# A change to a kernel

A Trainium2 kernel in raw Bass. Each change is traced through the code before it is run; then its result is given, and at the end why.

## The inputs

From the reference program:

~~~python
kernel_name = 'mk_hybrid_d1_jaxref_r8_f080b5'
_drawn_inputs = setup_inputs
def setup_inputs(seed: int=0):
    np.random.seed(seed)
    _w = jnp.asarray
    def _L0_attn_a_setup():
        import jax, jax.numpy as jnp
        import numpy as np
        EMB, KDIM, B, S = (128, 64, 8, 256)
        key = jax.random.key(seed)
        kx, kq, kk, kv1, kv2 = jax.random.split(key, 5)
        def xavier(k, shape):
            fan_in, fan_out = shape
            lim = (6.0 / (fan_in + fan_out)) ** 0.5
            return jax.random.uniform(k, shape, jnp.float32, -lim, lim)
        return {'x': jax.random.normal(kx, (B, S, EMB), jnp.float32), 'w_q': xavier(kq, (EMB, KDIM)), 'w_k': xavier(kk, (EMB, KDIM)), 'w_v1': xavier(kv1, (EMB, KDIM)), 'w_v2': xavier(kv2, (KDIM, EMB))}
    _L0_attn_a_in = _L0_attn_a_setup()
    def _L0_attn_b_setup():
        import math
        import jax, jax.numpy as jnp
        import numpy as np
        B, C, D = (4, 256, 128)
        DQ = DV = 64
        H = 16
        key = jax.random.key(seed)
        kx, kq, kk, kv, kw = jax.random.split(key, 5)
        x = jax.random.normal(kx, (B, C, D), dtype=jnp.float32)
        Q = jax.random.normal(kq, (DQ, D, H), dtype=jnp.float32) / math.sqrt(D)
        K = jax.random.normal(kk, (DQ, D, H), dtype=jnp.float32) / math.sqrt(D)
        V = jax.random.normal(kv, (DV, D, H), dtype=jnp.float32) / math.sqrt(D)
        W = jax.random.normal(kw, (D, DV, H), dtype=jnp.float32) / math.sqrt(DV)
        return {'x': x, 'Q': Q, 'K': K, 'V': V, 'W': W}
    _L0_attn_b_in = _L0_attn_b_setup()
    def _L0_ffn_setup():
        import jax, jax.numpy as jnp
        import numpy as np
        TOP_K = 2
        key = jax.random.key(seed)
        ks = jax.random.split(key, 5)
        B, S, D, H, E = (2, 256, 128, 352, 8)
        x = jax.random.normal(ks[0], (B, S, D), dtype=jnp.float32)
        Wg = jax.random.normal(ks[1], (E, D), dtype=jnp.float32) * 0.02
        W1 = jax.random.normal(ks[2], (E, H, D), dtype=jnp.float32) * 0.02
        W2 = jax.random.normal(ks[3], (E, H, D), dtype=jnp.float32) * 0.02
        W3 = jax.random.normal(ks[4], (E, D, H), dtype=jnp.float32) * 0.02
        return {'x': x, 'Wg': Wg, 'W1': W1, 'W2': W2, 'W3': W3}
    _L0_ffn_in = _L0_ffn_setup()
    _d = {'L0_attn_a_x': _L0_attn_a_in['x'], 'L0_attn_a_w_q': _L0_attn_a_in['w_q'], 'L0_attn_a_w_k': _L0_attn_a_in['w_k'], 'L0_attn_a_w_v1': _L0_attn_a_in['w_v1'], 'L0_attn_a_w_v2': _L0_attn_a_in['w_v2'], 'L0_attn_b_Q': _L0_attn_b_in['Q'], 'L0_attn_b_K': _L0_attn_b_in['K'], 'L0_attn_b_V': _L0_attn_b_in['V'], 'L0_attn_b_W': _L0_attn_b_in['W'], 'L0_ffn_Wg': _L0_ffn_in['Wg'], 'L0_ffn_W1': _L0_ffn_in['W1'], 'L0_ffn_W2': _L0_ffn_in['W2'], 'L0_ffn_W3': _L0_ffn_in['W3']}
    _x0 = _d['L0_attn_a_x']
    _d['L0_attn_a_x'] = jax.random.normal(jax.random.fold_in(jax.random.key(seed), 1), (8, 512, 128), dtype=_x0.dtype)
    del _x0
    return _d
def setup_inputs(seed=0):
    import zlib
    import numpy as np
    out = dict(_drawn_inputs(seed))
    spreads = {}
    factors = {'L0_attn_b_Q': 8.0,
     'L0_attn_b_K': 8.0,
     'L0_ffn_Wg': 7.452,
     'L0_ffn_W1': 6.702,
     'L0_ffn_W2': 6.659,
     'L0_ffn_W3': 6.679}
    for name, (base, spread) in spreads.items():
        noise = np.random.default_rng([zlib.crc32(name.encode()), seed]).standard_normal(out[name].shape)
        drawn = base * np.exp(spread * noise) if base else spread * noise
        out[name] = jnp.asarray(drawn.astype(out[name].dtype))
    for name, factor in factors.items():
        out[name] = (out[name] * factor).astype(out[name].dtype)
    return out
~~~

## The kernel

This version passes the check below. Parts that the changes do not touch are left out, as marked.

~~~python
import concourse.bass as bass
from concourse import mybir
from contextlib import ExitStack
F32 = mybir.dt.float32
F32R = mybir.dt.float32r
BF16 = mybir.dt.bfloat16
ALU = mybir.AluOpType
ACT = mybir.ActivationFunctionType
AX = mybir.AxisListType
P = 128
NB, T, D = 8, 512, 128
QT = T // P
KD = 64
NH = 16
NP = NH // 2
NE, EH = 8, 352
NC = 3
EC = NE * NC
LAST = EH - 2 * P
EHP = 2848
EPS = 1e-5
MASKED = -3.0e38
P_AT = [0, 128, 384, 768]
# ... lines 24 to 29 stand in the diff
    if not isinstance(value, int) or value > 0:
        eng.wait_ge(sem, value)
def wait_apart(nc, dve, g, sem, value):
    wait(dve, sem, value)
    if not isinstance(value, int):
        nc.vector.memset(g.unused[:], 0.0)
def tokens(b):
    return bass.ds(b * T, T)
def tile(b, t):
    return b * QT + t
def three_passes(nc, out, st, mv, start, stop):
    nc.tensor.matmul(out, st[0], mv[0], start=start, stop=False)
    nc.tensor.matmul(out, st[0], mv[1], start=False, stop=False)
    return nc.tensor.matmul(out, st[1], mv[0], start=False, stop=stop)
# ... lines 44 to 51 left out
class Norm:
    def __init__(self, nc, ctx, name, xn=None):
        sb = lambda n, s, d: ctx.enter_context(nc.sbuf_tensor(f"{name}_{n}", s, d))
        sem = lambda n: ctx.enter_context(nc.semaphore(f"{name}_{n}"))
        self.stats = sb("stats", [P, QT, 6], F32)
        self.mv = sb("mv", [P, QT, 2], F32)
        self.veps = sb("veps", [P, QT], F32)
        self.rstd = sb("rstd", [P, QT], F32)
        self.xn = sb("xn", [P, T], F32) if xn is None else xn
# ... lines 61 to 64 left out
        self.xn_done = sem("xn_done")
        self.xnt_full = sem("xnt_full")
        self.hi_done = sem("hi_done")
        self.lo_done = sem("lo_done")
def norm_stats(nc, dve, g, n, b):
    for t in range(QT):
        nc.vector.bn_stats(n.stats[:, t, :], g.x_tok[:, tile(b, t), :]).then_inc(n.stats_done, 1)
    wait(dve, n.rstd_done, b)
    wait_apart(nc, dve, g, n.stats_done, b * QT + QT)
    for t in range(QT):
        nc.vector.bn_aggr(n.mv[:, t, :], n.stats[:, t, :]).then_inc(n.mv_done, 1)
def norm_rstd(nc, pool, g, n, b):
    wait(pool, n.xn_done, b * QT)
    pool.wait_ge(n.mv_done, b * QT + QT)
# ... lines 79 to 88 stand in the diff
def norm_transpose(nc, pe, g, n, b, bank):
    pe.wait_ge(n.xn_done, b * QT + QT)
    for t in range(QT):
        last = nc.tensor.transpose(bank[:, t * P:t * P + P], n.xn[:, t * D:t * D + D], g.ident[:])
    last.then_inc(n.xnt_full, 1)
def norm_hi(nc, act, g, n, b, bank):
    act.wait_ge(n.xnt_full, b + 1)
    nc.scalar.activation(g.xn_hi[:, tokens(b)], bank[:], ACT.Copy).then_inc(n.hi_done, 1)
def norm_lo(nc, dve, g, n, b, bank):
    dve.wait_ge(n.hi_done, b + 1)
    nc.vector.tensor_tensor(g.xn_lo[:, tokens(b)], bank[:], g.xn_hi[:, tokens(b)].bitcast(F32),
                            ALU.subtract).then_inc(n.lo_done, 1)
def prepare(nc, g, ins):
    x, w_q, w_k, w_v1, w_v2, Q, K, V, W, Wg, W1, W2, W3 = ins
    with ExitStack() as ctx:
        sb = lambda n, s, d: ctx.enter_context(nc.sbuf_tensor(n, s, d))
        pb = lambda n: ctx.enter_context(nc.psum_tensor(n, [P, 512], F32))
# ... lines 106 to 115 left out
        bank = [pb(f"prep_bank{i}") for i in range(4)]
        x_in = [sem(f"x_in{b}") for b in range(NB)]
# ... lines 118 to 135 left out
        for i, (parts, scale) in enumerate(((g.b_q, 1.0 / 128), (g.b_k, 1.0), (g.b_v, 1.0))):
            raw = qkv_raw[i][:].rearrange("p q h -> p h q")
            hi, lo = (part[:].rearrange("p (h q) -> p h q", h=NH) for part in parts)
# ... lines 139 to 146 left out
        for c in range(0, EC, 4):
            at = [(c + k) // NC * EH + (c + k) % NC * P for k in range(4)]
# ... lines 149 to 201 left out
        def _(dve):
            dve.wait_ge(consts, 13)
            for i in range(4):
                raw, scale, hi, lo, loaded, count = direct[i]
# ... lines 206 to 220 left out
            for i in range(4, len(direct)):
                raw, scale, hi, lo, loaded, count = direct[i]
# ... lines 223 to 230 left out
        def _(act):
            act.wait_ge(consts, 13)
            for i in range(4):
                raw, scale, hi, lo, loaded, count = direct[i]
                act.wait_ge(loaded, count)
                nc.scalar.activation(hi, raw, ACT.Copy, scale=scale).then_inc(direct_hi, 1)
            with act.Fori(0, NB) as b:
                norm_hi(nc, act, g, n, b, norm_bank[0])
            for i in range(4, len(direct)):
                raw, scale, hi, lo, loaded, count = direct[i]
                act.wait_ge(loaded, count)
                nc.scalar.activation(hi, raw, ACT.Copy, scale=scale).then_inc(direct_hi, 1)
            for i, (tiles, loaded, count, hi, lo) in enumerate(groups):
                act.wait_ge(turned, i + 1)
                nc.scalar.activation(hi, bank[i % 4][:, 0:len(tiles) * tiles[0][2]], ACT.Copy).then_inc(turned_hi, 1)
        @block.tensor
        def _(pe):
# ... lines 248 to 252 left out
            for i, (tiles, loaded, count, hi, lo) in enumerate(groups):
                pe.wait_ge(loaded, count)
                wait(pe, turned_lo, i - 3)
                for k, (src, ident, width) in enumerate(tiles):
                    last = nc.tensor.transpose(bank[i % 4][:, k * width:k * width + width], src, ident)
                last.then_inc(turned, 1)
class Head:
    def __init__(self, nc, ctx, name, g, probs, v_cols):
        sb = lambda n, s, d: ctx.enter_context(nc.sbuf_tensor(f"{name}_{n}", s, d))
        pb = lambda n: ctx.enter_context(nc.psum_tensor(f"{name}_{n}", [P, 512], F32))
        sem = lambda n: ctx.enter_context(nc.semaphore(f"{name}_{n}"))
        self.ident, self.ident_bf, self.mask = g.ident, g.ident_bf, g.mask
        self.probs = [sb(f"probs{i}", [P, NPT], F32) for i in range(probs)]
        self.pt = (sb("pt_hi", [P, NPT], F32R), sb("pt_lo", [P, NPT], F32R))
        self.neg_max = sb("neg_max", [P, QT], F32)
        self.sums = sb("sums", [P, QT], F32)
        self.recip = sb("recip", [P, QT], F32)
        self.v = sb("v", [P, v_cols], F32R)
        self.y = sb("y", [P, T], F32)
# ... lines 272 to 282 stand in the diff
        self.s_full = sem("s_full")
        self.max_done = sem("max_done")
        self.exp_done = sem("exp_done")
        self.recip_done = sem("recip_done")
        self.probs_done = sem("probs_done")
        self.pv_full = sem("pv_full")
        self.low_done = sem("low_done")
        self.y_done = sem("y_done")
        self.y_hi_done = sem("y_hi_done")
        self.y_lo_done = sem("y_lo_done")
        self.z_full = sem("z_full")
        self.z_done = sem("z_done")
        self.zt_full = sem("zt_full")
        self.x_done = sem("x_done")
        self.x_cur_in = sem("x_cur_in")
def split_hi(nc, act, hd, r, n, dst, src=lambda bank: bank[:]):
    act.wait_ge(hd.filled, r + 1)
    nc.scalar.activation(dst, src(hd.ring[n % 3]), ACT.Copy).then_inc(hd.ring_hi, 1)
# ... lines 301 to 310 stand in the diff
                last = nc.tensor.transpose(hd.ring[(n + k) % 3][:, to:to + P],
                                           probs[:, P_AT[i] + j * P:P_AT[i] + j * P + P], hd.ident[:])
        last.then_inc(hd.filled, 1)
def head_transposed_hi(nc, act, hd, r, n):
    for k, (_, at, width) in enumerate(PT_BANKS):
        split_hi(nc, act, hd, r + k, n + k, hd.pt[0][:, at:at + width], lambda bank: bank[:, 0:width])
def head_transposed_lo(nc, dve, hd, r, n):
# ... lines 318 to 336 stand in the diff
    dve.wait_ge(hd.exp_done, u * QT + QT)
    wait(dve, hd.probs_done, u * QT)
    nc.vector.reciprocal(hd.recip[:], hd.sums[:]).then_inc(hd.recip_done, 1)
def head_probs(nc, pool, hd, u, probs):
    pool.wait_ge(hd.recip_done, u + 1)
    for i in range(QT):
        part = probs[:, P_AT[i]:P_AT[i] + (i + 1) * P]
        nc.gpsimd.tensor_tensor(part, part, hd.recip[:, i:i + 1].to_broadcast([P, (i + 1) * P]),
                                ALU.mult).then_inc(hd.probs_done, 1)
def head_pv(nc, pe, hd, u, r_end, v_at):
    pe.wait_ge(hd.ring_lo, r_end)
    wait(pe, hd.y_done, u)
    for j in range(QT):
        v = hd.v[:, v_at(j):v_at(j) + 2 * KD]
        for part in range(2):
            last = nc.tensor.matmul(hd.pv_bank[:, j * P:T], v, hd.pt[part][:, PT_AT[j]:PT_AT[j] + T - j * P],
                                    start=(j == 0 and part == 0), stop=(j == QT - 1 and part == 1))
    last.then_inc(hd.pv_full, 1)
def head_low(nc, act, hd, u, row, split):
    act.wait_ge(hd.pv_full, u + 1)
    wait(act, hd.y_lo_done, split)
    nc.scalar.activation(hd.y[row:row + KD, :], hd.pv_bank[KD:P, :], ACT.Copy).then_inc(hd.low_done, 1)
def head_y(nc, dve, hd, u, row):
    dve.wait_ge(hd.low_done, u + 1)
    y = hd.y[row:row + KD, :]
    nc.vector.tensor_tensor(y, hd.pv_bank[0:KD, :], y, ALU.add).then_inc(hd.y_done, 1)
def output_copy(nc, act, hd, b):
    act.wait_ge(hd.z_full, b + 1)
    nc.scalar.activation(hd.z[:], hd.z_bank[:], ACT.Copy).then_inc(hd.z_done, 1)
# ... lines 366 to 377 stand in the diff
    for part, src in zip(hd.x_cur, (g.xn_hi, g.xn_lo)):
        sp.dma_start(part[:].bitcast(F32), src[:, tokens(b)].bitcast(F32)).then_inc(hd.x_cur_in, 16)
def attention_a(nc, g):
    RA = 6
    with ExitStack() as ctx:
        hd = Head(nc, ctx, "a", g, 1, QT * 2 * KD)
        sb = lambda n, s, d: ctx.enter_context(nc.sbuf_tensor(n, s, d))
        n = Norm(nc, ctx, "n1", hd.z)
        q_stack = sb("q_stack", [P, T], F32R)
        k_twice = (sb("k_twice_hi", [P, T], F32R), sb("k_twice_lo", [P, T], F32R))
# ... lines 388 to 400 left out
        def _(sp):
            load_x_cur(sp, g, hd, 0)
            with sp.Fori(1, NB) as b:
                sp.wait_ge(hd.filled, t_at(b - 1) + 4)
                load_x_cur(sp, g, hd, b)
        @block.gpsimd
        def _(pool):
            def body(b):
                if live(b):
                    head_probs(nc, pool, hd, b, hd.probs[0])
                if live(b - 3):
                    norm_rstd(nc, pool, g, n, b - 3)
            steps(pool, body)
        @block.tensor
# ... lines 415 to 431 stand in the diff
                        last = three_passes(nc, hd.ring[2][:, t * KD:t * KD + KD],
                                            [x[:, t * P:t * P + P] for x in hd.x_cur],
                                            [g.a_wv1[0][:], g.a_wv1[1][:]], True, True)
                    last.then_inc(hd.filled, 1)
                if live(b):
                    for k, w in enumerate((g.a_wq, g.a_wk)):
                        wait(pe, hd.ring_lo, b * RA + k - 2)
                        three_passes(nc, hd.ring[k][:], [w[0][:], w[1][:]],
# ... lines 440 to 462 stand in the diff
                    head_transposed_hi(nc, act, hd, t_at(b - 1), 2)
                    split_hi(nc, act, hd, t_at(b - 1) + 3, 2, v_parts[0], v_bank)
                if live(b):
                    split_hi(nc, act, hd, b * RA, 0, q_stack[:])
                    split_hi(nc, act, hd, b * RA + 1, 1, k_twice[0][:])
                if live(b - 3):
                    output_copy(nc, act, hd, b - 3)
                if live(b - 2):
# ... lines 471 to 483 stand in the diff
                    head_transposed_lo(nc, dve, hd, t_at(b - 1), 2)
                    split_lo(nc, dve, hd, t_at(b - 1) + 3, 2, v_parts[1], v_parts[0], v_bank)
                if live(b):
                    dve.wait_ge(hd.ring_hi, b * RA + 1)
                    nc.vector.tensor_tensor(q_stack[KD:P, :], hd.ring[0][KD:P, :], q_stack[KD:P, :].bitcast(F32),
                                            ALU.subtract).then_inc(hd.ring_lo, 1)
                    split_lo(nc, dve, hd, b * RA + 1, 1, k_twice[1][:], k_twice[0][:])
                if live(b - 2):
                    dve.wait_ge(hd.y_hi_done, b - 1)
# ... lines 493 to 499 stand in the diff
                    norm_stats(nc, dve, g, n, b - 3)
                    norm_apply(nc, dve, g, n, b - 3)
            steps(dve, body)
def experts(nc, g, name, out=None):
    with ExitStack() as ctx:
        sb = lambda n, s, d: ctx.enter_context(nc.sbuf_tensor(f"{name}_{n}", s, d))
        pb = lambda n: ctx.enter_context(nc.psum_tensor(f"{name}_{n}", [P, 512], F32))
        sem = lambda n: ctx.enter_context(nc.semaphore(f"{name}_{n}"))
# ... lines 508 to 513 left out
        scores = sb("scores", [P, QT * NE], F32)
# ... lines 515 to 543 left out
        def _(pe):
            def turn(b, e):
# ... lines 546 to 551 left out
                for t in range(QT):
                    last = nc.tensor.transpose(turn_bank[:, t * P:t * P + P], y_sb[:, t * P:t * P + P], g.ident[:])
                last.then_inc(y_turned, 1)
            def body(b):
                for c in range(EC):
                    m = b * EC + c
                    e, k = divmod(c, NC)
                    if live(b):
                        mv = [x[:, tokens(b)] for x in (g.xn_hi, g.xn_lo)]
# ... lines 561 to 596 left out
            def body(b):
                for c in range(EC):
                    m = b * EC + c
                    if live(b):
                        act.wait_ge(gate_full, m + 1)
                        wait(act, hidden_done, m - 1)
                        nc.scalar.activation(act_gate[c % 2][:], gate_bank[c % 2][:], ACT.Silu).then_inc(silu_done, 1)
                        if c == 4:
                            act.wait_ge(sc_full, b + 1)
                            nc.scalar.activation(scores_t[:], turn_bank[:], ACT.Copy).then_inc(sc_copied, 1)
                    b1, c1 = lagging(b, c, 1)
                    if live(b1):
                        act.wait_ge(hidden_done, m)
                        wait(act, chunk_done, m - 3)
                        nc.scalar.activation(hidden_parts[c1 % 3][0][:], hidden[c1 % 2][:],
                                             ACT.Copy).then_inc(hi_done, 1)
                    b5, c5 = lagging(b, c, 5)
                    if c5 % NC == 0 and live(b5):
                        e5 = c5 // NC
                        act.wait_ge(chunk_done, b5 * EC + c5 + NC)
                        wait(act, y_turned, b5 * NE + e5)
                        nc.scalar.activation(y_sb[:], y_bank[e5 % 2][:], ACT.Copy).then_inc(y_copied, 1)
                    if out is None and c == 8 and live(b - 1):
                        norm_hi(nc, act, g, n, b - 1, turn_bank)
            each_sequence(act, body)
        @block.vector
        def _(dve):
# ... lines 624 to 655 left out
            def body(b):
                for c in range(EC):
                    m = b * EC + c
                    if live(b):
                        dve.wait_ge(up_full, m + 1)
                        dve.wait_ge(silu_done, m + 1)
                        wait(dve, lo_done, m - 1)
                        nc.vector.tensor_tensor(hidden[c % 2][:], act_gate[c % 2][:], up_bank[c % 2][:],
                                                ALU.mult).then_inc(hidden_done, 1)
                    b1, c1 = lagging(b, c, 1)
                    if live(b1):
                        dve.wait_ge(hi_done, m)
                        hi, lo = hidden_parts[c1 % 3]
# ... lines 669 to 691 left out
        def _(sp):
            if out is not None:
                with sp.Fori(0, NB) as b:
                    sp.wait_ge(added, b * NE + NE)
                    sp.dma_start(out[bass.ds(b * T, T), :].rearrange("(t p) d -> p t d", p=P),
                                 g.x_tok[:, bass.ds(b * QT, QT), :]).then_inc(stored, 16)
                sp.wait_ge(stored, NB * 16)
# ... lines 699 to 717 stand in the diff
        hd = Head(nc, ctx, "b", g, 2, 2 * VW)
        sb = lambda n, s, d: ctx.enter_context(nc.sbuf_tensor(n, s, d))
        n = Norm(nc, ctx, "n3", hd.z)
        q = (sb("q_hi", [P, T], F32R), sb("q_lo", [P, T], F32R))
# ... lines 722 to 890 stand in the diff
    with ExitStack() as ctx:
        sb = lambda n, s, d: ctx.enter_context(nc.sbuf_tensor(n, s, d))
        pair = lambda n, s: (sb(f"{n}_hi", s, F32R), sb(f"{n}_lo", s, F32R))
        g.x_tok = sb("x_tok", [P, NB * QT, D], F32)
        g.xn_hi, g.xn_lo = pair("xn", [P, NB * T])
        g.w1, g.w2 = pair("w1", [P, EHP]), pair("w2", [P, EHP])
        g.w3 = pair("w3", [P, EC * P])
        g.wg = pair("wg", [P, P])
        g.b_q, g.b_k, g.b_v = (pair(f"b_{c}", [P, NH * KD]) for c in "qkv")
        g.b_w = pair("b_w", [P, NP * P])
        g.ident = sb("ident", [P, P], F32)
        g.ident_bf = sb("ident_bf", [P, P], BF16)
        g.mask = sb("mask", [P, P], BF16)
        g.earlier = sb("earlier", [P, NE, NE], F32)
# ... lines 905 to 919 left out
def kernel(**inputs):
# ... lines 921 to 926 left out
    for name in _INS:
        a = _np.ascontiguousarray(inputs[name])
        arrays[f"in_{name}_dram"] = a
        args.append(nc.dram_tensor(f"in_{name}_dram", a.shape, _mybir.dt.from_np(a.dtype), kind="ExternalInput").ap())
# ... lines 931 to 934 left out
~~~

## The check

Each version is built for the chip and then run in the instruction-level simulator with its race detector on. The run must end, and the outputs must be finite and agree with the reference within bounds. A version can fail by a data race, a semaphore race, a deadlock, NaN or inf, wrong values, a read of memory that it has not written, or a refusal by the build. The simulator fills memory that was never written with NaN and refuses most reads of bytes that still belong to an earlier tile.

## Change 1, to the kernel above

~~~diff
--- before.py
+++ after.py
@@ -24,6 +24,8 @@
 PT_AT = {0: 0, 1: 512, 3: 896, 2: 1024}
 PT_BANKS = [((0,), 0, 512), ((1, 3), 512, 512), ((2,), 1024, 256)]
 NPT = 1280
+S_GROUPS = ((0, 1), (2,), (3,))
+S_AT = {0: (0, 0), 1: (0, P), 2: (1, 0), 3: (2, 0)}
 def live(b):
     return not isinstance(b, int) or 0 <= b < NB
 def wait(eng, sem, value):
@@ -79,10 +81,11 @@
     nc.gpsimd.tensor_tensor(n.veps[:], n.mv[:, :, 1], g.eps[:], ALU.add).then_inc(n.veps_done, 1)
     pool.wait_ge(n.veps_done, b + 1)
     nc.gpsimd.tensor_tensor(n.rstd[:], n.veps[:], g.minus_half[:], ALU.pow).then_inc(n.rstd_done, 1)
-def norm_apply(nc, dve, g, n, b):
+def norm_apply(nc, dve, g, n, b, xn_free=False):
     dve.wait_ge(n.rstd_done, b + 1)
     dve.wait_ge(n.mv_done, b * QT + QT)
-    wait(dve, n.xnt_full, b)
+    if not xn_free:
+        wait(dve, n.xnt_full, b)
     for t in range(QT):
         nc.vector.tensor_scalar(n.xn[:, t * D:t * D + D], g.x_tok[:, tile(b, t), :], n.mv[:, t, 0:1], n.rstd[:, t:t + 1],
                                 ALU.subtract, ALU.mult).then_inc(n.xn_done, 1)
@@ -272,11 +275,10 @@
         self.y_parts = (sb("y_hi", [P, T], F32R), sb("y_lo", [P, T], F32R))
         self.z = sb("z", [P, T], F32)
         self.x_cur = (sb("x_cur_hi", [P, T], F32R), sb("x_cur_lo", [P, T], F32R))
-        self.s_bank = [pb(f"s_bank{i}") for i in range(2)]
+        self.s_bank = [pb(f"s_bank{i}") for i in range(len(S_GROUPS))]
         self.ring = [pb(f"ring{i}") for i in range(3)]
         self.pv_bank = pb("pv_bank")
         self.z_bank = pb("z_bank")
-        self.aux_bank = pb("aux_bank")
         self.filled = sem("filled")
         self.ring_hi = sem("ring_hi")
         self.ring_lo = sem("ring_lo")
@@ -301,10 +303,10 @@
 def split_lo(nc, dve, hd, r, n, dst, hi, src=lambda bank: bank[:]):
     dve.wait_ge(hd.ring_hi, r + 1)
     nc.vector.tensor_tensor(dst, src(hd.ring[n % 3]), hi.bitcast(F32), ALU.subtract).then_inc(hd.ring_lo, 1)
-def head_transpose(nc, pe, hd, u, probs, r, n):
+def head_transpose(nc, pe, hd, u, probs, bank_free, n):
     pe.wait_ge(hd.probs_done, u * QT + QT)
     for k, (key_tiles, at, width) in enumerate(PT_BANKS):
-        wait(pe, hd.ring_lo, r + k - 2)
+        bank_free(k)
         for j in key_tiles:
             for i in range(j, QT):
                 to = PT_AT[j] - at + (i - j) * P
@@ -318,19 +320,24 @@
     for k, (_, at, width) in enumerate(PT_BANKS):
         split_lo(nc, dve, hd, r + k, n + k, hd.pt[1][:, at:at + width], hd.pt[0][:, at:at + width],
                  lambda bank: bank[:, 0:width])
+def s_tile(hd, i, at=0):
+    bank, col = S_AT[i]
+    return hd.s_bank[bank][:, col + at:col + (i + 1) * P]
+def s_free(pe, hd, u, group):
+    wait(pe, hd.exp_done, (u - 1) * QT + S_GROUPS[group][-1] + 1)
 def head_mask(nc, hd, i):
-    return nc.tensor.matmul(hd.s_bank[i % 2][:, i * P:i * P + P], hd.ident_bf[:], hd.mask[:],
-                            start=False, stop=True)
-def head_max(nc, dve, hd, u):
-    for i in range(QT):
-        dve.wait_ge(hd.s_full, u * QT + i + 1)
-        nc.vector.tensor_reduce(hd.neg_max[:, i:i + 1], hd.s_bank[i % 2][:, 0:(i + 1) * P], AX.X, ALU.max,
+    return nc.tensor.matmul(s_tile(hd, i, i * P), hd.ident_bf[:], hd.mask[:], start=False, stop=True)
+def head_max(nc, dve, hd, u, group):
+    dve.wait_ge(hd.s_full, u * len(S_GROUPS) + group + 1)
+    for i in S_GROUPS[group]:
+        nc.vector.tensor_reduce(hd.neg_max[:, i:i + 1], s_tile(hd, i), AX.X, ALU.max,
                                 negate=True).then_inc(hd.max_done, 1)
-def head_exp(nc, act, hd, u, probs):
-    wait(act, hd.recip_done, u)
-    for i in range(QT):
-        act.wait_ge(hd.max_done, u * QT + i + 1)
-        nc.scalar.activation(probs[:, P_AT[i]:P_AT[i] + (i + 1) * P], hd.s_bank[i % 2][:, 0:(i + 1) * P],
+def head_exp(nc, act, hd, u, group, probs):
+    if group == 0:
+        wait(act, hd.recip_done, u)
+    act.wait_ge(hd.max_done, u * QT + S_GROUPS[group][-1] + 1)
+    for i in S_GROUPS[group]:
+        nc.scalar.activation(probs[:, P_AT[i]:P_AT[i] + (i + 1) * P], s_tile(hd, i),
                              ACT.Exp, bias=hd.neg_max[:, i:i + 1],
                              accum_out=hd.sums[:, i:i + 1]).then_inc(hd.exp_done, 1)
 def head_recip(nc, dve, hd, u):
@@ -366,12 +373,12 @@
 def output_transpose(nc, pe, hd, b):
     pe.wait_ge(hd.z_done, b + 1)
     for t in range(QT):
-        last = nc.tensor.transpose(hd.aux_bank[:, t * P:t * P + P], hd.z[:, t * P:t * P + P], hd.ident[:])
+        last = nc.tensor.transpose(hd.z_bank[:, t * P:t * P + P], hd.z[:, t * P:t * P + P], hd.ident[:])
     last.then_inc(hd.zt_full, 1)
 def output_add(nc, dve, g, hd, b):
     dve.wait_ge(hd.zt_full, b + 1)
     rows = g.x_tok[:, bass.ds(b * QT, QT), :]
-    nc.vector.tensor_tensor(rows, rows, hd.aux_bank[:].rearrange("p (t d) -> p t d", t=QT),
+    nc.vector.tensor_tensor(rows, rows, hd.z_bank[:].rearrange("p (t d) -> p t d", t=QT),
                             ALU.add).then_inc(hd.x_done, 1)
     wait_apart(nc, dve, g, hd.x_done, b + 1)
 def load_x_cur(sp, g, hd, b):
@@ -415,17 +422,12 @@
         def _(pe):
             def body(b):
                 if live(b - 4):
-                    norm_transpose(nc, pe, g, n, b - 4, hd.aux_bank)
-                if live(b - 3):
-                    pe.wait_ge(hd.y_lo_done, b - 2)
-                    wait(pe, hd.z_done, b - 3)
-                    three_passes(nc, hd.z_bank[:], [w[:] for w in g.a_wv2], [y[0:KD, :] for y in hd.y_parts],
-                                 True, True).then_inc(hd.z_full, 1)
+                    norm_transpose(nc, pe, g, n, b - 4, hd.z_bank)
                 if live(b - 2):
                     head_pv(nc, pe, hd, b - 2, t_at(b - 2) + 4, lambda j: j * 2 * KD)
                 if live(b - 1):
                     r = t_at(b - 1)
-                    head_transpose(nc, pe, hd, b - 1, hd.probs[0], r, 2)
+                    head_transpose(nc, pe, hd, b - 1, hd.probs[0], lambda k: pe.wait_ge(hd.ring_lo, r + k - 2), 2)
                     pe.wait_ge(hd.ring_lo, r + 1)
                     pe.wait_ge(hd.x_cur_in, b * 32)
                     for t in range(QT):
@@ -440,23 +442,28 @@
                                      [x[:, tokens(b)] for x in (g.xn_hi, g.xn_lo)], True,
                                      True).then_inc(hd.filled, 1)
                 if live(b - 3):
+                    pe.wait_ge(hd.y_lo_done, b - 2)
                     wait(pe, n.lo_done, b - 3)
-                    output_transpose(nc, pe, hd, b - 3)
+                    three_passes(nc, hd.z_bank[:], [w[:] for w in g.a_wv2], [y[0:KD, :] for y in hd.y_parts],
+                                 True, True).then_inc(hd.z_full, 1)
                 if live(b):
                     pe.wait_ge(hd.ring_lo, b * RA + 2)
-                    for i in range(QT):
-                        wait(pe, hd.exp_done, b * QT + i - 1)
-                        keys = (i + 1) * P
-                        for part in range(2):
-                            nc.tensor.matmul(hd.s_bank[i % 2][:, 0:keys], q_stack[:, i * P:i * P + P],
-                                             k_twice[part][:, 0:keys], start=(part == 0), stop=False)
-                        head_mask(nc, hd, i).then_inc(hd.s_full, 1)
+                    for group, tiles in enumerate(S_GROUPS):
+                        s_free(pe, hd, b, group)
+                        for i in tiles:
+                            for part in range(2):
+                                nc.tensor.matmul(s_tile(hd, i), q_stack[:, i * P:i * P + P],
+                                                 k_twice[part][:, 0:(i + 1) * P], start=(part == 0), stop=False)
+                            last = head_mask(nc, hd, i)
+                        last.then_inc(hd.s_full, 1)
+                if live(b - 3):
+                    output_transpose(nc, pe, hd, b - 3)
             steps(pe, body)
         @block.scalar
         def _(act):
             def body(b):
                 if live(b - 4):
-                    norm_hi(nc, act, g, n, b - 4, hd.aux_bank)
+                    norm_hi(nc, act, g, n, b - 4, hd.z_bank)
                 if live(b - 2):
                     head_low(nc, act, hd, b - 2, 0, b - 2)
                 if live(b - 1):
@@ -471,13 +478,14 @@
                     act.wait_ge(hd.y_done, b - 1)
                     nc.scalar.activation(hd.y_parts[0][0:KD, :], hd.y[0:KD, :], ACT.Copy).then_inc(hd.y_hi_done, 1)
                 if live(b):
-                    head_exp(nc, act, hd, b, hd.probs[0])
+                    for group in range(len(S_GROUPS)):
+                        head_exp(nc, act, hd, b, group, hd.probs[0])
             steps(act, body)
         @block.vector
         def _(dve):
             def body(b):
                 if live(b - 4):
-                    norm_lo(nc, dve, g, n, b - 4, hd.aux_bank)
+                    norm_lo(nc, dve, g, n, b - 4, hd.z_bank)
                 if live(b - 2):
                     head_y(nc, dve, hd, b - 2, 0)
                 if live(b - 1):
@@ -493,7 +501,8 @@
                     nc.vector.tensor_tensor(hd.y_parts[1][0:KD, :], hd.y[0:KD, :], hd.y_parts[0][0:KD, :].bitcast(F32),
                                             ALU.subtract).then_inc(hd.y_lo_done, 1)
                 if live(b):
-                    head_max(nc, dve, hd, b)
+                    for group in range(len(S_GROUPS)):
+                        head_max(nc, dve, hd, b, group)
                     head_recip(nc, dve, hd, b)
                 if live(b - 3):
                     output_add(nc, dve, g, hd, b - 3)
@@ -699,19 +708,22 @@
 def attention_b(nc, g):
     VQ = 4
     VW = QT * VQ * 2 * KD
-    turn_at, qk_at, v_at, at = [], {}, {}, 0
-    for h in range(NH):
-        if h % 2 and h < NH - 1:
-            qk_at[(h + 1) // 2] = at
+    NORM = 7
+    NORM_BANKS = ((0, 2), (2, 3), (3, 4))
+    slots = [NH - 1, *range(NH - 1)]
+    turn_at, qk_at, v_at, at = {}, {}, {}, 0
+    for h in slots:
+        if h % 2:
+            qk_at[(h + 1) // 2 % NP] = at
             at += 2
-        turn_at.append(at)
+        turn_at[h] = at
         at += 3
-        if h == 0:
-            qk_at[0] = at
-            at += 2
         if h % VQ == 0:
             v_at[h // VQ] = at
             at += 2
+        if h == NORM:
+            norm_at = at
+            at += len(NORM_BANKS)
     RB = at
     assert RB % 3 == 0
     with ExitStack() as ctx:
@@ -722,169 +734,190 @@
         k = (sb("k_hi", [P, T], F32R), sb("k_lo", [P, T], F32R))
         block = ctx.enter_context(nc.Block())
         def entry(b, at):
-            return b * RB - 3 + at
+            if isinstance(b, int) and b == 0:
+                return at - sum(3 for gone in (turn_at[NH - 1], turn_at[0], norm_at) if at > gone)
+            if isinstance(b, int) and b == NB:
+                kept = (turn_at[NH - 1], turn_at[0], norm_at)
+                return NB * RB - 9 + sum(min(3, at - k) for k in kept if at > k)
+            return b * RB - 9 + at
+        def bank_free(pe, b, at):
+            wait(pe, hd.ring_lo, entry(b, at) - (0 if isinstance(b, int) and b == NB else 2))
         def v_parts(quarter, i):
             v = hd.v[:, quarter % 2 * VW + i * VW // 2:quarter % 2 * VW + (i + 1) * VW // 2]
             v = v.rearrange("p (h c) -> p h c", c=2 * KD)
             return v[:, :, 0:KD], v[:, :, KD:2 * KD], lambda bank: bank[:].rearrange("p (h c) -> p h c", c=KD)
         def head_at(b, h, lag):
-            return (b, h - lag) if h >= lag else (b - 1, h - lag + NH)
+            b, h = (b, h - lag) if h >= lag else (b - 1, h - lag + NH)
+            return b, h, b * NH + h
+        def norm_xn(part, b, tiles):
+            return part[:, bass.ds(b * T + tiles[0] * P, (tiles[1] - tiles[0]) * P)]
+        def norm_width(tiles):
+            return lambda bank: bank[:, 0:(tiles[1] - tiles[0]) * P]
         @block.sync
         def _(sp):
             load_x_cur(sp, g, hd, 0)
             with sp.Fori(1, NB) as b:
-                sp.wait_ge(hd.filled, entry(b - 1, qk_at[NP - 1] + 2))
+                sp.wait_ge(hd.filled, entry(b - 1, v_at[NH // VQ - 1] + 2))
                 load_x_cur(sp, g, hd, b)
         @block.gpsimd
         def _(pool):
-            def body(b):
-                for h in range(NH):
+            def body(step):
+                for h in slots:
+                    b = step - 1 if h == NH - 1 else step
+                    if live(b - 1) and h == 4:
+                        norm_rstd(nc, pool, g, n, b - 1)
                     if live(b):
                         head_probs(nc, pool, hd, b * NH + h, hd.probs[h % 2])
-                    if live(b - 1) and h == 3:
-                        norm_rstd(nc, pool, g, n, b - 1)
             each_sequence(pool, body)
         @block.tensor
         def _(pe):
-            def project(b, p):
+            def project(step, b, p):
                 for i, w in enumerate((g.b_q, g.b_k)):
-                    r = entry(b, qk_at[p] + i)
-                    wait(pe, hd.ring_lo, r - 2)
-                    three_passes(nc, hd.ring[(qk_at[p] + i) % 3][:], [v[:, p * P:p * P + P] for v in w],
-                                 [x[:] for x in hd.x_cur], True, True).then_inc(hd.filled, 1)
+                    at = qk_at[p] + i
+                    bank_free(pe, step, at)
+                    three_passes(nc, hd.ring[at % 3][:], [v[:, p * P:p * P + P] for v in w],
+                                 [x[:, tokens(b)] for x in (g.xn_hi, g.xn_lo)], True, True).then_inc(hd.filled, 1)
             def values(b, quarter):
+                if quarter == 0:
+                    pe.wait_ge(hd.x_cur_in, b * 32 + 32)
                 cols = slice(quarter * VQ * KD, (quarter + 1) * VQ * KD)
                 for i in range(2):
-                    r = entry(b, v_at[quarter] + i)
-                    wait(pe, hd.ring_lo, r - 2)
+                    at = v_at[quarter] + i
+                    bank_free(pe, b, at)
                     for j in range(2):
                         t = 2 * i + j
-                        last = three_passes(nc, hd.ring[(v_at[quarter] + i) % 3][:, j * VQ * KD:(j + 1) * VQ * KD],
+                        last = three_passes(nc, hd.ring[at % 3][:, j * VQ * KD:(j + 1) * VQ * KD],
                                             [x[:, t * P:t * P + P] for x in hd.x_cur],
                                             [v[:, cols] for v in g.b_v], True, True)
                     last.then_inc(hd.filled, 1)
-            def scores(b, h):
-                if h % 2 == 0:
-                    pe.wait_ge(hd.ring_lo, entry(b, qk_at[h // 2] + 2))
+            def scores(step, b, h, group):
+                if h % 2 == 0 and group == 0:
+                    pe.wait_ge(hd.ring_lo, entry(step, qk_at[h // 2] + 2))
                 rows = slice(h % 2 * KD, h % 2 * KD + KD)
-                for i in range(QT):
-                    wait(pe, hd.exp_done, (b * NH + h) * QT + i - 1)
-                    keys = (i + 1) * P
+                s_free(pe, hd, b * NH + h, group)
+                for i in S_GROUPS[group]:
                     st = [v[rows, i * P:i * P + P] for v in q]
-                    mv = [v[rows, 0:keys] for v in k]
-                    three_passes(nc, hd.s_bank[i % 2][:, 0:keys], st, mv, True, False)
-                    head_mask(nc, hd, i).then_inc(hd.s_full, 1)
-            def body(b):
-                for h in range(NH):
-                    u = b * NH + h
-                    b2, h2 = head_at(b, h, 2)
-                    b1, h1 = head_at(b, h, 1)
-                    if live(b) and h:
-                        scores(b, h)
-                    if live(b) and h % 2 and h < NH - 1:
-                        project(b, (h + 1) // 2)
+                    mv = [v[rows, 0:(i + 1) * P] for v in k]
+                    three_passes(nc, s_tile(hd, i), st, mv, True, False)
+                    last = head_mask(nc, hd, i)
+                last.then_inc(hd.s_full, 1)
+            def head_products(step, b, h, u):
+                made_in = turn_at[(h + 1) % NH]
+                made = entry(step - 1 if h == NH - 3 else step, made_in + 3)
+                v0 = h // VQ % 2 * VW + h % VQ * 2 * KD
+                head_pv(nc, pe, hd, u, made, lambda j: v0 + j * VQ * 2 * KD)
+            def output(b, p):
+                pe.wait_ge(hd.y_lo_done, b * NP + p + 1)
+                if p == 0:
+                    wait(pe, hd.x_done, b)
+                last = three_passes(nc, hd.z_bank[:], [w[:, p * P:p * P + P] for w in g.b_w],
+                                    [y[:] for y in hd.y_parts], p == 0, p == NP - 1)
+                if p == NP - 1:
+                    last.then_inc(hd.z_full, 1)
+            def norm_turned(b):
+                pe.wait_ge(n.xn_done, b * QT + QT)
+                for k, tiles in enumerate(NORM_BANKS):
+                    bank_free(pe, b + 1, norm_at + k)
+                    for t in range(*tiles):
+                        last = nc.tensor.transpose(hd.ring[(norm_at + k) % 3][:, (t - tiles[0]) * P:(t - tiles[0] + 1) * P],
+                                                   n.xn[:, t * D:t * D + D], g.ident[:])
+                    last.then_inc(hd.filled, 1)
+            def body(step):
+                for h in slots:
+                    b = step - 1 if h == NH - 1 else step
+                    b1, h1, u1 = head_at(b, h, 1)
+                    b2, h2, u2 = head_at(b, h, 2)
+                    b4, h4, u4 = head_at(b, h, 4)
+                    if live(b):
+                        for group in range(3):
+                            scores(step, b, h, group)
+                    if h % 2 and live(step):
+                        project(step, step, (h + 1) // 2 % NP)
                     if live(b2):
-                        v0 = h2 // VQ % 2 * VW + h2 % VQ * 2 * KD
-                        r_end = entry(b, turn_at[h - 1] + 3) if h else entry(b - 1, turn_at[NH - 1] + 3)
-                        head_pv(nc, pe, hd, u - 2, r_end, lambda j: v0 + j * VQ * 2 * KD)
+                        head_products(step, b2, h2, u2)
                     if live(b1):
-                        head_transpose(nc, pe, hd, u - 1, hd.probs[h1 % 2], entry(b, turn_at[h]), turn_at[h])
-                    if live(b) and h == 0:
-                        pe.wait_ge(hd.x_cur_in, b * 32 + 32)
-                        project(b, 0)
+                        head_turned = turn_at[h]
+                        head_transpose(nc, pe, hd, u1, hd.probs[h1 % 2], lambda k: bank_free(pe, step, head_turned + k),
+                                       head_turned)
+                    if live(b - 1) and h == 3:
+                        output_transpose(nc, pe, hd, b - 1)
                     if live(b) and h % VQ == 0:
                         values(b, h // VQ)
-                    b4, h4 = head_at(b, h, 4)
-                    if h4 % 2 == 0 and live(b4):
-                        p = h4 // 2
-                        pe.wait_ge(hd.y_lo_done, b4 * NP + p + 1)
-                        if p == 0:
-                            wait(pe, hd.z_done, b4)
-                        last = three_passes(nc, hd.z_bank[:], [w[:, p * P:p * P + P] for w in g.b_w],
-                                            [y[:] for y in hd.y_parts], p == 0, p == NP - 1)
-                        if p == NP - 1:
-                            last.then_inc(hd.z_full, 1)
-                    if live(b) and h == 0:
-                        scores(b, 0)
-                    if live(b - 1) and h == 3:
-                        output_transpose(nc, pe, hd, b - 1)
-                    if live(b - 1) and h == 6:
-                        norm_transpose(nc, pe, g, n, b - 1, hd.aux_bank)
+                    if live(b4) and h4 % 2 == 0:
+                        output(b4, h4 // 2)
+                    if live(b - 1) and h == NORM:
+                        norm_turned(b - 1)
             each_sequence(pe, body)
         @block.scalar
         def _(act):
-            def project_hi(b, p):
-                for i, v in enumerate((q, k)):
-                    split_hi(nc, act, hd, entry(b, qk_at[p] + i), qk_at[p] + i, v[0][:])
-            def body(b):
-                for h in range(NH):
-                    u = b * NH + h
-                    b3, h3 = head_at(b, h, 3)
-                    if live(b) and h:
-                        head_exp(nc, act, hd, u, hd.probs[h % 2])
-                    if live(b) and h % 2 and h < NH - 1:
-                        project_hi(b, (h + 1) // 2)
-                    b2, h2 = head_at(b, h, 2)
+            def body(step):
+                for h in slots:
+                    b = step - 1 if h == NH - 1 else step
+                    b2, h2, u2 = head_at(b, h, 2)
+                    b3, h3, u3 = head_at(b, h, 3)
+                    if live(b):
+                        for group in range(3):
+                            head_exp(nc, act, hd, b * NH + h, group, hd.probs[h % 2])
+                    if h % 2 and live(step):
+                        at = qk_at[(h + 1) // 2 % NP]
+                        for i, v in enumerate((q, k)):
+                            split_hi(nc, act, hd, entry(step, at + i), at + i, v[0][:])
                     if live(b2):
-                        head_low(nc, act, hd, u - 2, h2 % 2 * KD, b2 * NP + h2 // 2)
+                        head_low(nc, act, hd, u2, h2 % 2 * KD, b2 * NP + h2 // 2)
+                    if live(b - 1) and h == 3:
+                        output_copy(nc, act, hd, b - 1)
                     if live(head_at(b, h, 1)[0]):
-                        head_transposed_hi(nc, act, hd, entry(b, turn_at[h]), turn_at[h])
-                    if live(b) and h == 0:
-                        project_hi(b, 0)
+                        head_transposed_hi(nc, act, hd, entry(step, turn_at[h]), turn_at[h])
                     if live(b) and h % VQ == 0:
                         for i in range(2):
                             hi, lo, bank = v_parts(h // VQ, i)
-                            split_hi(nc, act, hd, entry(b, v_at[h // VQ] + i), v_at[h // VQ] + i, hi, bank)
-                    if h3 % 2 == 0 and live(b3):
-                        act.wait_ge(hd.y_done, u - 1)
+                            split_hi(nc, act, hd, entry(step, v_at[h // VQ] + i), v_at[h // VQ] + i, hi, bank)
+                    if live(b3) and h3 % 2 == 0:
+                        act.wait_ge(hd.y_done, u2 + 1)
                         nc.scalar.activation(hd.y_parts[0][:], hd.y[:], ACT.Copy).then_inc(hd.y_hi_done, 1)
-                    if live(b) and h == 0:
-                        head_exp(nc, act, hd, u, hd.probs[0])
-                    if live(b - 1) and h == 2:
-                        output_copy(nc, act, hd, b - 1)
-                    if live(b - 1) and h == 6:
-                        norm_hi(nc, act, g, n, b - 1, hd.aux_bank)
+                    if live(b - 1) and h == NORM:
+                        for k_, tiles in enumerate(NORM_BANKS):
+                            split_hi(nc, act, hd, entry(step, norm_at + k_), norm_at + k_,
+                                     norm_xn(g.xn_hi, b - 1, tiles), norm_width(tiles))
             each_sequence(act, body)
         @block.vector
         def _(dve):
-            def project_lo(b, p):
-                for i, v in enumerate((q, k)):
-                    split_lo(nc, dve, hd, entry(b, qk_at[p] + i), qk_at[p] + i, v[1][:], v[0][:])
-            def body(b):
-                for h in range(NH):
+            def body(step):
+                for h in slots:
+                    b = step - 1 if h == NH - 1 else step
                     u = b * NH + h
-                    b3, h3 = head_at(b, h, 3)
-                    b2, h2 = head_at(b, h, 2)
-                    if live(b) and h:
-                        head_max(nc, dve, hd, u)
-                    if live(b) and h % 2 and h < NH - 1:
-                        project_lo(b, (h + 1) // 2)
+                    b2, h2, u2 = head_at(b, h, 2)
+                    b3, h3, u3 = head_at(b, h, 3)
+                    if live(b):
+                        for group in range(3):
+                            head_max(nc, dve, hd, u, group)
+                    if h % 2 and live(step):
+                        at = qk_at[(h + 1) // 2 % NP]
+                        for i, v in enumerate((q, k)):
+                            split_lo(nc, dve, hd, entry(step, at + i), at + i, v[1][:], v[0][:])
+                    if live(b):
+                        head_recip(nc, dve, hd, u)
                     if live(b2):
-                        head_y(nc, dve, hd, u - 2, h2 % 2 * KD)
-                    if live(b) and h:
-                        head_recip(nc, dve, hd, u)
+                        head_y(nc, dve, hd, u2, h2 % 2 * KD)
                     if live(head_at(b, h, 1)[0]):
-                        head_transposed_lo(nc, dve, hd, entry(b, turn_at[h]), turn_at[h])
-                    if live(b) and h == 0:
-                        project_lo(b, 0)
+                        head_transposed_lo(nc, dve, hd, entry(step, turn_at[h]), turn_at[h])
                     if live(b) and h % VQ == 0:
                         for i in range(2):
                             hi, lo, bank = v_parts(h // VQ, i)
-                            split_lo(nc, dve, hd, entry(b, v_at[h // VQ] + i), v_at[h // VQ] + i, lo, hi, bank)
-                    if h3 % 2 == 0 and live(b3):
+                            split_lo(nc, dve, hd, entry(step, v_at[h // VQ] + i), v_at[h // VQ] + i, lo, hi, bank)
+                    if live(b3) and h3 % 2 == 0:
                         dve.wait_ge(hd.y_hi_done, b3 * NP + h3 // 2 + 1)
                         nc.vector.tensor_tensor(hd.y_parts[1][:], hd.y[:], hd.y_parts[0][:].bitcast(F32),
                                                 ALU.subtract).then_inc(hd.y_lo_done, 1)
-                    if live(b) and h == 0:
-                        head_max(nc, dve, hd, u)
-                        head_recip(nc, dve, hd, u)
                     if live(b - 1) and h == 3:
                         output_add(nc, dve, g, hd, b - 1)
                         norm_stats(nc, dve, g, n, b - 1)
                     if live(b - 1) and h == 5:
-                        norm_apply(nc, dve, g, n, b - 1)
-                    if live(b - 1) and h == 6:
-                        norm_lo(nc, dve, g, n, b - 1, hd.aux_bank)
+                        norm_apply(nc, dve, g, n, b - 1, xn_free=True)
+                    if live(b - 1) and h == NORM:
+                        for k_, tiles in enumerate(NORM_BANKS):
+                            split_lo(nc, dve, hd, entry(step, norm_at + k_), norm_at + k_, norm_xn(g.xn_lo, b - 1, tiles),
+                                     norm_xn(g.xn_hi, b - 1, tiles), norm_width(tiles))
             each_sequence(dve, body)
 def build(nc, ins, out):
     g = Shared()
~~~

### Trace

1. Hunks in order.
 - `S_GROUPS`, `S_AT`: score tiles 0 and 1 share bank 0, tile 2 has bank 1, tile 3 has bank 2.
 - `norm_apply`: `xn_free` drops the `xnt_full` wait.
 - `Head`: three `s_bank`, no `aux_bank`.
 - `head_transpose`: the bank wait becomes a callback.
 - `s_tile`, `s_free`, `head_mask`, `head_max`, `head_exp`: per group; `s_full` counts 3 per unit.
 - `output_transpose`, `output_add`: `z_bank` instead of `aux_bank`.
 - `attention_a`: the `z_bank` product moves after the projections, the output transpose after the scores.
 - `attention_b`: slot order 15, 0..14; new ring table, `entry` and `bank_free`; `project` reads `g.xn_*`; the norm goes through the ring; `output` waits on `x_done`.

2. PSUM space: 3 + 3 + 1 + 1 = 8 banks, which is what the Trainium skill's PSUM page gives per partition. SBUF does not change in the diff.

3. Score tiles. Tile 0 is columns 0:128, tile 1 is 128:384 with its mask at 256:384, tile 2 is 0:384 with its mask at 256:384, tile 3 is 0:512. Does tile 1's `start` harm tile 0 in the shared bank? The PSUM page says that a first matmul clears bits over the bank, not data. Tile 0's mask matmul is issued earlier and matmuls complete in order, so nothing more accumulates on tile 0. Closed.

4. Score reuse. `s_free` waits `exp_done` >= (u-1)*4 + 2, +3, +4 for groups 0, 1, 2: the last reader of each bank in unit u-1. `neg_max` columns 0 and 1 are rewritten only after `s_full` of group 0, hence after exps 0 and 1 of u-1; columns 2 and 3 likewise. Do ACT and DVE meet in bank 0? `head_exp` waits `max_done` for the group's last tile, so both reductions are finished. `sums` is guarded by the `recip_done` wait at group 0, and later groups follow on the same queue.

5. `attention_a`, `z_bank`. In step b PE runs `norm_transpose(b-4)`, which waits `xn_done`. That follows `output_add(b-4)` on DVE through `x_done`, the stats and the apply, so the bank is free. The product for b-3 waits `n.lo_done` >= b-3, which is `norm_lo(b-4)`; that in turn waited for `hi_done`, so both readers are gone. `output_copy(b-3)` waits `z_full`; `output_transpose` waits `z_done` before overwriting; `output_add` waits `zt_full`. At b=3 the `lo_done` value is 0 and skipped, with no earlier user.

6. Deadlock there? The product needs `y_lo_done` >= b-2, made in step b-1. ACT reaches `output_copy` after the q and k splits, whose fills PE issues before the product. ACT's exps come after the copy, and PE's scores before the output transpose. No cycle. `y_parts` is rewritten by ACT only after `output_copy` waited `z_full`, so PE has read it. `hd.z` as `xn` is rewritten after `norm_hi(b-4)` waited `xnt_full`.

7. The callback in `attention_a` uses `pe.wait_ge` directly, without the skip for non-positive integers. `t_at` is left out. The bank numbers (q, k in ring 0, 1; turn from 2) and `RA` = 6 suggest `t_at(0)` = 2, which gives values 0, 1, 2. A wait for 0 is met at once, as in a documented loop that waits for `i*32` from i=0. Harmless.

8. Ring table of `attention_b`: `qk_at` = 0, 10, 18, 28, 36, 49, 57, 67; turns 15:2, 0:5, 1:12, 2:15, 3:20, 4:23, 5:30, 6:33, 7:38, 8:44, 9:51, 10:54, 11:59, 12:62, 13:69, 14:72; `v_at` 8, 26, 47, 65; `norm_at` 41. `RB` = 75, divisible by 3. PE fills, ACT splits and DVE subtracts run qk, turn, values, norm in every slot, the same order.

9. Entry numbers. Step 0 lacks turn 15, turn 0 and the norm: 66 fills. `entry(0, 8)` = 2 after qk 0 and 1; `entry(0, 10)` = 4; `entry(0, 44)` = 35. The missing pieces are threes, so bank = at % 3 still rotates. Step 1 starts at 66. After steps 1 to 7 there are 66 + 525 = 591 fills. Step 8: turn 15 at 591, turn 0 at 594, norm at 597.

10. Does step 8 break the rotation? Entry 590 was at 74, bank 2; entry 591 is at 2, also bank 2. A wait of entry-2 would be too weak, but `bank_free` subtracts 0 when b is `NB`, so it waits for 591 `ring_lo` counts. For k=1, `entry(8, 3)` = 592 waits on bank k=0 being drained; `filled` is incremented per bank, so ACT and DVE can do that. Closed.

11. PV operands. Head 13 runs in slot 15 and was turned in slot 14 of the prior step: `entry(step-1, 75)`, 66 for step 1 either as an integer or by the linear form. Head 14: `entry(step, 5)`, 594 at step 8. Head 15: `entry(8, 8)` = 597. All match. `pt` is overwritten by splits that wait for transposes issued after the PV matmuls.

12. q and k. Slot 15 of a step scores head 15 of step-1, then projects pair 0 of the current step; ACT overwrites q only after that fill, which follows the scores in PE order. `scores` for h=0 waits `entry(step, 2)`, 2 at step 0. The projection reads `g.xn_*` tokens(step); the norm writes tokens(step-1), disjoint. Step 0 tokens are complete from earlier blocks.

13. `x_cur`: sync waits `filled` >= `entry(b-1, 67)`, 58 for b=1 by both formulas, so the last values read is over. `values` waits (b+1)*32, the full count of both transfers. The norm of those tokens starts a step later, behind that wait.

14. v halves: quarter 0 in slot 0 overwrites heads 8-11 of the prior sequence, finished. Quarter 1 in slot 4 overwrites heads 12-15, whose last PV is in slot 1. Closed.

15. y and z. Pair p is split in slot 2p+3 after `y_done` of head 2p+1, and multiplied in slot 2p+4. The next y split follows a PV issued after that product, so `y_parts` is safe. `head_low` waits `y_lo_done` for the prior pair. Pair 7 multiplies in slot 2, copy and transpose in slot 3, add in slot 3; pair 0 of the next sequence in slot 4 waits `x_done` >= b, so `z_bank` is free.

16. `xn_free`: who protects `hd.z` in slot 5? The last norm transposes were awaited through `filled`, `ring_hi` and DVE's own `split_lo`. The current output transposes were awaited by `output_add` through `zt_full`. `norm_rstd` on the pool in slot 4 needs DVE slot 3 only, and DVE's slot 4 `recip` needs pool slot 3 only. No cycle. `norm_turned(b-1)` passes b+1 = step to `bank_free`, 8 at the end.

17. Slot-level progress: PE slot h scores need the exps of slot h-1; transposes need probabilities of slot h-1's head, produced by `recip` in slot h-1; DVE's lo splits of a slot follow PE fills issued earlier. Closed.

18. No fault was found. The riskiest new access is the step-8 transpose into bank 2 directly after entry 590; the `0 if isinstance(b, int) and b == NB else 2` line orders it. The unseen `each_sequence` and `t_at` leave a small residue. Forecast: it passes.

Verdict before the run: it passes the check (chance of passing: 87 in 100).

### Result

The version passed the check.

## Why change 1 passed

A near version failed with a data race:

~~~text
PsumBankConflict: PSUM bank conflict (core 0): Activation READ(a_s_bank0) and the earlier DVE READ(a_s_bank0) both use PSUM bank 0, partitions 0-31, and nothing orders them: the earlier instruction is DVE instruction #144 and engine Activation is only synchronized with DVE instructions through #143.
Prior Instruction I-1256 : DVE TensorReduce out=[dt.float32@a_neg_max_set+1:[[4, 128], [1, 1]]] in=[dt.float32@a_s_bank0_set+128:[[512, 128], [1, 256]]] op=AluOpType.max axis=AxisListType.X negate=True  update:S[a_max_done]++1
[cut]
~~~

From that version to this one:

~~~diff
--- before.py
+++ after.py
@@ -336,6 +336,6 @@
     if group == 0:
         wait(act, hd.recip_done, u)
+    act.wait_ge(hd.max_done, u * QT + S_GROUPS[group][-1] + 1)
     for i in S_GROUPS[group]:
-        act.wait_ge(hd.max_done, u * QT + i + 1)
         nc.scalar.activation(probs[:, P_AT[i]:P_AT[i] + (i + 1) * P], s_tile(hd, i),
                              ACT.Exp, bias=hd.neg_max[:, i:i + 1],
~~~

The change puts score tiles 0 and 1 in one PSUM bank: `S_AT = {0: (0, 0), 1: (0, P), ...}` gives bank 0 columns 0:128 and 128:384. DVE reduces both, then ACT exponentiates both. Disjoint columns do not help: the Trainium skill's PSUM page says two engines on one bank and quadrant collide, reads against reads included.

What keeps them apart is one wait before the loop in `head_exp`: `act.wait_ge(hd.max_done, u * QT + S_GROUPS[group][-1] + 1)`. For group 0 of unit 0 it needs 2, so both reductions have ended before the first exponential.

The near version waited inside the loop for `u * QT + i + 1`, so tile 0's exponential needed only 1. Its message names DVE I-1256, reading `a_s_bank0` from column 128 for 256 elements into `neg_max` column 1, which is tile 1. ACT was ordered only through #143 and the reduction is #144. The message is cut before the ACT instruction; likely it is tile 0's exponential.

In the kernel before the change the per-tile wait was enough: `i % 2` put tiles 0 and 1 in different banks, and tile 2 refilled bank 0 only after `wait(pe, hd.exp_done, b * QT + i - 1)`, so its reduction came after exponential 0.

In the other direction, `s_free` holds the refill until the group's exponentials are done.

The trace in hindsight. The forecast was right. Step 4 decided it: "`head_exp` waits `max_done` for the group's last tile", the exact line the near version lacks. Step 18 ranked the step-8 transpose as riskiest; its 590 and 591 recount correctly, but the near version's run broke at step 4's place. Step 17 is false in "produced by `recip`": `head_probs` on the Pool engine scales them and increments `probs_done`; `recip` only supplies the factor, and progress still holds. Step 7 rests on a guessed `t_at(0)` = 2, and `each_sequence` is left out. The ring table, the 66 and 591 fills and the PV counts recount as stated. The pass settles the checker's view of the ring waits and progress; no chip run is shown.

To carry over. When score tiles are packed into one PSUM bank, check that the second engine waits for every access of the first engine to that bank, not only for its own tile's; reads against reads and disjoint columns still conflict.
